# Six Euler steps of a normalised two-convolution block with DCT branch

A Trainium2 kernel in raw Bass, and a series of changes to it. Each change is traced through the code, then its result is given.

Images are worked in groups of two slots, and each of the six Euler steps runs four convolution phases (three in LAST) that TensorE accumulates in PSUM pairs. ScalarE evacuates the pairs and applies the normalisation with ReLU. VectorE gathers statistics, splits activations into a high and a low part for the next convolution and updates the state in `euler`. GpSimd raises variances to the power -0.5, patches the wrap and seam rows and normalises half images; in MID steps one half image of the next group also passes through the DCT on TensorE, ScalarE and VectorE. The order between the engines, and much of the order within one, comes from explicit semaphore counts, computed from the group, step, phase and pair.

## The inputs

The reference program's inputs, by name, type and shape:

~~~text
x: float32 [16, 32, 112, 112]
L1_conv_gn1_w: float32 [32]
L1_conv_gn1_b: float32 [32]
L1_conv_conv1_w: float32 [32, 33, 3, 3]
L1_conv_conv1_b: float32 [32]
L1_conv_gn2_w: float32 [32]
L1_conv_gn2_b: float32 [32]
L1_conv_conv2_w: float32 [32, 33, 3, 3]
L1_conv_conv2_b: float32 [32]
L1_conv_gn3_w: float32 [32]
L1_conv_gn3_b: float32 [32]
~~~

## The kernel

This version passes the check below. Parts that the changes do not touch are left out, as marked.

~~~python
from contextlib import ExitStack
import numpy as np
import concourse.bass as bass
from concourse import mybir
F32 = mybir.dt.float32
F16 = mybir.dt.float16
BF16 = mybir.dt.bfloat16
I32 = mybir.dt.int32
ALU = mybir.AluOpType
ACT = mybir.ActivationFunctionType
AX_X = mybir.AxisListType.X
RMAX = bass.bass_isa.ReduceOp.max
C = 32
H = 112
NA = H // 2
NB = NA + 1
P = NA + 1
HALF = NA // 2
AROWS = NA + 3
SLOTS = 2
STEPS = 6
DT = 1.0 / STEPS
EPS = 1e-5
R = 7
NP = 4
SEG = R * NA
BANK = 512
CQ = C // 2
NBATCH = CQ // 4
PIECE = CQ * H * H // 128
Z1, Z2, Y, IZ, IY, X0 = range(6)
MID, FOUR, FIVE, LAST_MID, LAST = range(5)
STATS = {
# ... lines 34 to 39 left out
POSTS = {
# ... lines 41 to 46 left out
PRES = {MID: [(Z1, 0), (Z1, 1)],
        FOUR: [(Z1, 0), (Z1, 1), (IZ, 0)],
        FIVE: [(Z1, 0), (IZ, 1), (Z1, 1)],
        LAST_MID: [(Z1, 0), (Z1, 1)],
        LAST: [(Z1, 0), (Z1, 1)]}
NPOST = 4
NHALF_STEPS = 11
MEAN, E2, MS, ES, CYZ, VAR, VE, RSTD, SC, BI, T1, T2 = range(12)
NCOV = 4
HI_ACT, HI_DVE = 10, 6
G1, B1, G2, B2, G3, B3, CB1, CB2 = range(8)
LO_ROW = 32
PHASES = (("X", 0), ("X", 1), ("Y", 0), ("X", 2), ("Y", 1), ("X", 3), ("Y", 2), ("Y", 3))
PAIR_BANKS = ((0, 1, 2, 0), (1, 2, 0, 1), (2, 0, 1, 2), (2, 0, 1, 2))
PAIR_LAG = ((3, 3, 3, 3), (3, 3, 3, 3), (3, 3, 3, 3), (1, 4, 4, 3))
TOP, BOTTOM, COLUMN = 0, NA, 2 * NA
RIM = 2 * NA + R + 1
def dct_matrix():
    k = np.arange(H)[:, None].astype(np.float64)
    m = np.arange(H)[None, :].astype(np.float64)
    d = np.cos(np.pi * (2.0 * m + 1.0) * k / (2.0 * H))
    scale = np.full((H, 1), np.sqrt(2.0 / H))
    scale[0, 0] = np.sqrt(1.0 / H)
    return (scale * d).astype(np.float32)
def constants():
# ... lines 72 to 107 left out
def build(nc, x, wt, w0, par, dct_c, mats_c, coef_c, ind_c, x1d, yd, out):
    B = x.shape[0]
    GROUPS = B // SLOTS
    NHALF = 2 * B
    HALVES = 2 * SLOTS
    with ExitStack() as ctx:
        def sb(name, shape, dt=F32):
            return ctx.enter_context(nc.sbuf_tensor(name, shape, dt))
        def pb(name, banks=1):
            return ctx.enter_context(nc.psum_tensor(name, [128, banks * BANK], F32))
        def sem(name):
            return ctx.enter_context(nc.semaphore(name))
# ... lines 120 to 144 left out
        FIRST, SECOND = (xs[:], xn[:], x1s[:], bn0[:], m0[:]), (xsb, xnb, x1b, bn0b[:], m0b[:])
# ... lines 146 to 180 left out
        bn_done = sem("bn_done")
        pre_done = sem("pre_done")
        stat_done = sem("stat_done")
        stat_read = sem("stat_read")
        post_done = sem("post_done")
        pow_done = sem("pow_done")
        r_done = sem("r_done")
        hi_act = sem("hi_act")
        hi_dve = sem("hi_dve")
        cov_done = sem("cov_done")
        yz_done = sem("yz_done")
        lo_done = sem("lo_done")
        wrap_copied = sem("wrap_copied")
        seam_copied = sem("seam_copied")
        fix_done = sem("fix_done")
        sp_gate = sem("sp_gate")
        bias_set = sem("bias_set")
        dve_gate = sem("dve_gate")
        pool_gate = sem("pool_gate")
# ... lines 200 to 230 left out
        out_tail = sem("out_tail")
        def conv_at(g, s, phase):
            return 1 + 4 * (STEPS * g + s) + phase
        def events_before(table, first, g, s, kind):
# ... lines 235 to 239 left out
            return first + (4 * mid + four + five) * g + in_group
        def stats_before(g, s, kind):
            return events_before(STATS, HALVES + 2 * SLOTS, g, s, kind)
        def posts_before(g, s, kind):
# ... lines 244 to 246 left out
        def first_place(n):
            return n - SLOTS
# ... lines 249 to 273 left out
        def part_rows(t, k):
            return part(t, k).rearrange("p n (i j) -> p n i j", j=NA)
# ... lines 276 to 285 left out
        def _(sp):
# ... lines 287 to 348 left out
            LG = GROUPS - 1
# ... lines 350 to 363 left out
            with sp.Fori(0, HALVES) as s:
                last_piece(LG, LG * HALVES + s)
            sp.wait_ge(sq_done, 2 * NP * STEPS * LG + 3)
            for slot in range(SLOTS):
                sp.wait_ge(y_new[slot], 16 * GROUPS)
# ... lines 369 to 393 left out
        def _(pool):
            def rsqrt(slot, kind, n):
                at = Y if kind == IY else kind
                pool.wait_ge(post_done, NPOST * n + 2)
                nc.gpsimd.tensor_tensor(col(small, slot, at, RSTD), col(small, slot, at, VE),
                                        half[:, 0:1], ALU.pow).then_inc(pow_done, 1)
            def wrap_rows(slot, c, wraps, pows):
                def row(q, i):
                    return hb[slot][q * C:(q + 1) * C, :, i * P + 1:i * P + 1 + NA]
                pool.wait_ge(pow_done, pows)
                pool.wait_ge(lo_done, NP * c + 1)
                pool.sem_inc(pool_gate, 1)
                nc.gpsimd.tensor_copy(row(0, NA), row(0, 0)).then_inc(wrap_copied, 1)
                pool.wait_ge(wrap_copied, 3 * wraps + 1)
                pool.sem_inc(pool_gate, 1)
                nc.gpsimd.tensor_copy(row(2, NA), row(2, 0)).then_inc(wrap_copied, 1)
                pool.wait_ge(wrap_copied, 3 * wraps + 2)
                pool.sem_inc(pool_gate, 1)
                nc.gpsimd.memset(row(0, 0), 0.0).then_inc(wrap_copied, 1)
                pool.wait_ge(wrap_copied, 3 * wraps + 3)
                pool.sem_inc(pool_gate, 1)
                nc.gpsimd.memset(row(2, 0), 0.0).then_inc(fix_done, 1)
                pool.wait_ge(fix_done, c + 1)
            def seam(slot, c, seams, pows):
                def row(p, idx):
                    return ha[slot][p * 64:(p + 1) * 64, :, idx * P + 1:idx * P + 1 + NA]
                pool.wait_ge(pow_done, pows)
                pool.wait_ge(lo_done, NP * c + 1)
                pool.sem_inc(pool_gate, 1)
                nc.gpsimd.tensor_copy(row(0, HALF + 1), row(1, HALF + 2)).then_inc(seam_copied, 1)
                pool.wait_ge(seam_copied, seams + 1)
                pool.sem_inc(pool_gate, 1)
                nc.gpsimd.tensor_copy(row(1, HALF + 1), row(0, HALF + 2)).then_inc(fix_done, 1)
                pool.wait_ge(fix_done, c + 1)
            def per_channel(v):
                return v.rearrange("p (c o) -> p c o", o=1).broadcast_to([H, CQ, H])
            def half_rsqrt(n, m):
                pool.wait_ge(s_m0, NHALF_STEPS * (n + 1))
                nc.gpsimd.tensor_tensor(m[:, 4, 0:CQ], m[:, 3, CQ:2 * CQ], half[0:H, :], ALU.pow).then_inc(pow0, 1)
            def normalise_half(n):
                pool.wait_ge(pow0, n + 1)
                nc.gpsimd.tensor_tensor(m0[:, 6, CQ:2 * CQ], m0[:, 6, 0:CQ], m0[:, 4, 0:CQ], ALU.mult
                                        ).then_inc(s_nb, 1)
                pool.wait_ge(s_nb, n - HALVES + 1)
                pool.sem_inc(pool_gate, 1)
                for c in range(CQ):
                    last = nc.gpsimd.tensor_scalar(xn[:, c, :], xs[:, c, :], m0[:, 4, c:c + 1],
                                                   m0[:, 6, CQ + c:CQ + c + 1], ALU.mult, ALU.add)
                last.then_inc(xn_done, 1)
            def setup():
                for slot in range(SLOTS):
                    pool.memset(ha[slot][:].bitcast(F32), 0.0).then_inc(pool_set, 1)
                    pool.memset(hb[slot][:].bitcast(F32), 0.0).then_inc(pool_set, 1)
                pool.wait_ge(s_max, 1)
                for conv in range(2):
                    nc.gpsimd.partition_all_reduce(epsc[:, conv:conv + 1], small[:, 0, conv, 0:1], 128, RMAX
                                                   ).then_inc(pool_set, 1)
            pool.memset(half[:], -0.5).then_inc(pool_set, 1)
            pool.wait_ge(pool_set, 1)
            for image in range(SLOTS):
                half_rsqrt(2 * image, m0)
                nc.gpsimd.tensor_tensor(xn[:], xs[:], per_channel(m0[:, 2, 0:CQ]), ALU.subtract).then_inc(s_xn, 1)
                half_rsqrt(2 * image + 1, m0b)
                pool.wait_ge(s_xn, 2 * image + 1)
                nc.gpsimd.tensor_tensor(xn[:], xn[:], per_channel(m0[:, 4, 0:CQ]), ALU.mult).then_inc(s_xn, 1)
                if image == 0:
                    setup()
# ... lines 461 to 465 left out
            rsqrt(1, IY, 3)
            seam(1, 1, 1, 4)
            def step(g, s, kind):
                first = posts_before(g, s, kind)
                def rsqrt_of(what, slot):
                    n = first + POSTS[kind].index((what, slot))
                    rsqrt(slot, what, n)
                    return n + 1
                fixes = 2 * (STEPS * g + s)
                pows = rsqrt_of(Z1, 0)
                wrap_rows(0, conv_at(g, s, 1), fixes, pows)
                if kind == FIVE:
                    rsqrt_of(IZ, 1)
                pows = rsqrt_of(Z1, 1)
                wrap_rows(1, conv_at(g, s, 2), fixes + 1, pows)
                if kind == MID:
                    half_rsqrt(HALVES * (g + 1) + s, m0)
                    normalise_half(HALVES * (g + 1) + s)
                if kind == FIVE:
                    rsqrt_of(IY, 0)
                rsqrt_of(Z2, 0)
                if kind == LAST:
                    rsqrt_of(Z2, 1)
                    return
                pows = rsqrt_of(*((IY, 1) if kind == FIVE else (Y, 0)))
                seam(0, conv_at(g, s, 3), fixes + 2, pows)
                pows = rsqrt_of(Z2, 1)
                if kind != FIVE:
                    pows = rsqrt_of(Y, 1)
                seam(1, conv_at(g, s, 4), fixes + 3, pows)
                if kind == FOUR:
                    rsqrt_of(IZ, 0)
            with pool.Fori(0, GROUPS - 1) as g:
                with pool.Fori(0, HALVES) as s:
                    step(g, s, MID)
# ... lines 501 to 510 left out
        def _(act):
            def set_bias(conv, t, n):
# ... lines 513 to 519 left out
                act.wait_ge(bias_set, 2 * n + 2)
            def evacuate(slot, conv, phase, k, c):
                act.wait_ge(pair_done, NP * c + k + 1)
                at = 2 * BANK * PAIR_BANKS[phase][k]
                def move(dst, src, parts=slice(0, 128), **more):
                    return nc.scalar.activation(dst, src, ACT.Identity, bias=bias_now[parts, conv:conv + 1], **more)
                pair = cps[:, at:at + 2 * BANK].rearrange("p (n m) -> p n m", n=2)[:, :, 0:SEG]
                if conv == 1:
                    move(part(z[slot], k), pair, accum_out=zsum[:, slot, k, 0:1]).then_inc(evac_done, 1)
                    return
                if k == 0:
                    move(z[slot][:, 0:NA], cps[:, at:at + NA])
                    pair = cps[:, at + NA:at + 2 * BANK - NA].rearrange("p (n m) -> p n m", n=2)[:, :, 0:SEG]
                if k == NP - 1:
                    last = at + BANK + (R - 1) * NA
                    move(z[slot][0:32, 0:NA], cps[0:32, last:last + NA], slice(0, 32))
                    move(z[slot][64:96, 0:NA], cps[64:96, last:last + NA], slice(64, 96)).then_inc(row_done, 1)
                move(part(z[slot][:, NA:NB * NA], k), pair).then_inc(evac_done, 1)
            def squares(slot, k, c, n):
                act.wait_ge(evac_done, NP * c + k + 1)
                act.wait_ge(sq_done, n + 1)
                nc.scalar.activation(unread_z[:, k % 2], part(z[slot], k), ACT.Square,
                                     accum_out=zsum[:, slot, k, 1:2]).then_inc(sq_done, 1)
            def activate(slot, kind, k, hi=True):
                src = {Z1: z, Y: y, IY: xa}[kind][slot]
                coefs = dict(bias=col(small, slot, kind, BI), scale=col(small, slot, kind, SC))
                if hi:
                    dst = (hb_rows if kind == Z1 else ha_rows)(slot, 0, k)
                    nc.scalar.activation(dst, part_rows(src, k), ACT.Relu, **coefs).then_inc(hi_act, 1)
                nc.scalar.activation(part(z[slot], k), part(src, k), ACT.Relu, **coefs).then_inc(r_done, 1)
            def start_state(slot, n, post):
                act.wait_ge(post_done, post)
                nc.scalar.activation(xa[slot][:], xa[slot][:], ACT.Identity, bias=col(small, slot, IZ, BI),
                                     scale=col(small, slot, IZ, SC), accum_out=isum[:, slot, 0:1]
                                     ).then_inc(y0_done, 1)
            def start_squares(slot, n, adds=None):
                act.wait_ge(y0_done, n + 1)
                act.wait_ge(isq_done, n + 1)
# ... lines 558 to 563 left out
            def batch_copy(b, n, src):
                act.wait_ge(t_done, n + 1)
                nc.scalar.copy(ts[:, b % 2, :, :].rearrange("p c k -> p (c k)"), src[0:H, 0:4 * H]
                               ).then_inc(ts_done, 1)
# ... lines 568 to 588 left out
            def step(g, s, kind):
# ... lines 590 to 595 left out
                def final_state(slot, k):
                    act.wait_ge(yup_done, yup + NP * slot + 2 * k + 2)
                    act.wait_ge(post_done, posted(Z2, slot))
                    v = y[slot][:].rearrange("p (n m) -> p n m", n=2)[:, :, 2 * k * SEG:2 * (k + 1) * SEG]
                    nc.scalar.activation(v, v, ACT.Identity, bias=last_shift[:, slot:slot + 1]).then_inc(fin_done, 1)
                def state_part(slot, k, hi):
                    act.wait_ge(yup_done, yup + NP * slot + k + 1)
                    what = IY if kind == FIVE else Y
                    act.wait_ge(post_done, posted(what, slot))
                    activate(slot, what, k, hi)
# ... lines 606 to 660 left out
                    final_state(1, 0)
                    final_state(1, 1)
                    return
                c = conv_at(g, s, 3)
                def copied(b):
                    if kind == MID:
                        batch_copy(b, NBATCH * hn + b, dps)
                copied(0)
                evacuate(0, 0, 3, 0, c)
                state_part(1, 0, True)
                copied(1)
                state_part(1, 1, True)
                evacuate(0, 0, 3, 1, c)
                copied(2)
                state_part(1, 2, True)
                evacuate(0, 0, 3, 2, c)
                copied(3)
                evacuate(0, 0, 3, 3, c)
                state_part(1, 3, True)
                if kind == FIVE:
                    final_state(1, 0)
                    final_state(1, 1)
            with act.Fori(0, GROUPS - 1) as g:
                with act.Fori(0, HALVES) as s:
                    step(g, s, MID)
                step(g, 4, FOUR)
                step(g, 5, FIVE)
            with act.Fori(0, STEPS - 1) as s:
# ... lines 689 to 691 left out
        def _(dve):
# ... lines 693 to 783 left out
            def finish_setup():
                for slot in range(SLOTS):
                    go(nc.vector.tensor_copy(shift[:, slot:slot + 1], gb[:, 5:6]))
                settled()
                nc.vector.tensor_copy(epsc[:], gb[:, 6:8]).then_inc(set_done, 1)
# ... lines 789 to 793 left out
            def pre(slot, kind, groups, n):
# ... lines 795 to 799 left out
                nc.vector.scalar_tensor_tensor(out=col(small, slot, kind, E2), in0=col(small, slot, kind, MEAN),
                                               scalar=col(small, slot, kind, MEAN), in1=col(small, slot, kind, E2),
                                               op0=ALU.mult, op1=ALU.add).then_inc(pre_done, 1)
            def post(slot, kind, ev, n, last=False, meanwhile=None):
                done = NPOST * n
                at = Y if kind == IY else kind
                eps = {Z1: gb[:, 6:7], Z2: gb[:, 7:8]}.get(kind, EPS)
                gamma = {Z1: gb[:, 2:3], Z2: gb[:, 4:5], IY: gb[:, 0:1], IZ: 1.0}[kind]
                beta = {Z1: gb[:, 3:4], Z2: shift[:, slot:slot + 1], IY: gb[:, 1:2], IZ: zero[:, 0:1]}[kind]
                bias = col(small, slot, kind, BI)
                if kind == Z2:
                    bias = last_shift[:, slot:slot + 1]
                dve.wait_ge(stat_done, ev + 1)
                if kind == Z2:
                    nc.vector.tensor_reduce(col(small, slot, kind, MS, 3),
                                            sps[:, 0:3 * NP].rearrange("p (k n) -> p n k", n=3), AX_X, ALU.add
                                            ).then_inc(stat_read, 1)
                else:
                    nc.vector.tensor_copy(col(small, slot, at, MS, 2), sps[:, 0:2]).then_inc(stat_read, 1)
                dve.wait_ge(stat_read, ev + 2)
                nc.vector.scalar_tensor_tensor(out=col(small, slot, at, VAR), in0=col(small, slot, at, MS),
                                               scalar=col(small, slot, at, MS), in1=col(small, slot, at, ES),
                                               op0=ALU.mult, op1=ALU.subtract, reverse1=True).then_inc(post_done, 1)
                dve.wait_ge(post_done, done + 1)
                nc.vector.tensor_scalar(col(small, slot, at, VE), col(small, slot, at, VAR), 0.0, eps,
                                        ALU.max, ALU.add).then_inc(post_done, 1)
                if meanwhile:
                    meanwhile()
                dve.wait_ge(pow_done, n + 1)
                nc.vector.tensor_scalar(col(small, slot, kind, SC), col(small, slot, at, RSTD), gamma, None,
                                        ALU.mult).then_inc(post_done, 1)
                dve.wait_ge(post_done, done + 3)
                nc.vector.scalar_tensor_tensor(out=bias, in0=col(small, slot, at, MS),
                                               scalar=col(small, slot, kind, SC), in1=beta,
                                               op0=ALU.mult, op1=ALU.subtract, reverse1=True).then_inc(post_done, 1)
            def post_state(slot, ev, n, covs, meanwhile):
                done, mine = NPOST * n, NCOV * covs
                a, v = (lambda k, w=1: col(small, slot, Z2, k, w)), (lambda k: col(small, slot, Y, k))
                alpha = a(SC)
                dve.wait_ge(stat_done, ev + 1)
                nc.vector.tensor_reduce(a(MS, 3), sps[:, 0:3 * NP].rearrange("p (k n) -> p n k", n=3), AX_X, ALU.add
                                        ).then_inc(stat_read, 1)
                dve.wait_ge(stat_read, ev + 2)
                nc.vector.scalar_tensor_tensor(out=a(VAR), in0=a(MS), scalar=a(MS), in1=a(ES),
                                               op0=ALU.mult, op1=ALU.subtract, reverse1=True).then_inc(post_done, 1)
                dve.wait_ge(post_done, done + 1)
                nc.vector.tensor_scalar(a(VE), a(VAR), 0.0, gb[:, 7:8], ALU.max, ALU.add).then_inc(post_done, 1)
                nc.vector.tensor_scalar(a(T1), a(MS), 2.0, None, ALU.mult).then_inc(cov_done, 1)
                dve.wait_ge(cov_done, mine + 1)
                nc.vector.scalar_tensor_tensor(out=a(T2), in0=a(T1), scalar=v(MS), in1=a(CYZ),
                                               op0=ALU.mult, op1=ALU.subtract, reverse1=True).then_inc(cov_done, 1)
                dve.wait_ge(pow_done, n + 1)
                nc.vector.tensor_scalar(alpha, a(RSTD), gb[:, 4:5], None, ALU.mult).then_inc(post_done, 1)
                dve.wait_ge(post_done, done + 3)
                dve.wait_ge(cov_done, mine + 2)
                nc.vector.scalar_tensor_tensor(out=a(T1), in0=a(VAR), scalar=alpha, in1=a(T2),
                                               op0=ALU.mult, op1=ALU.add).then_inc(post_done, 1)
                dve.wait_ge(post_done, done + 4)
                nc.vector.scalar_tensor_tensor(out=v(VAR), in0=a(T1), scalar=alpha, in1=v(VAR),
                                               op0=ALU.mult, op1=ALU.add).then_inc(post_done, 1)
                dve.wait_ge(post_done, done + NPOST + 1)
                nc.vector.tensor_scalar(v(VE), v(VAR), 0.0, EPS, ALU.max, ALU.add).then_inc(post_done, 1)
                nc.vector.scalar_tensor_tensor(out=shift[:, slot:slot + 1], in0=a(MS), scalar=alpha,
                                               in1=shift[:, slot:slot + 1], op0=ALU.mult, op1=ALU.subtract,
                                               reverse1=True).then_inc(cov_done, 1)
                nc.vector.scalar_tensor_tensor(out=v(MS), in0=a(MS), scalar=alpha, in1=v(MS),
                                               op0=ALU.mult, op1=ALU.add).then_inc(cov_done, 1)
                meanwhile()
                dve.wait_ge(pow_done, n + 2)
                nc.vector.tensor_scalar(v(SC), v(RSTD), gb[:, 0:1], None, ALU.mult).then_inc(post_done, 1)
                dve.wait_ge(post_done, done + NPOST + 3)
                dve.wait_ge(cov_done, mine + 4)
                nc.vector.scalar_tensor_tensor(out=v(BI), in0=v(MS), scalar=v(SC), in1=gb[:, 1:2],
                                               op0=ALU.mult, op1=ALU.subtract, reverse1=True).then_inc(post_done, 1)
            def split(slot, conv, k, c, hi_by_act=None, hi_by_dve=None):
                lo, hi = (ha_rows, hb_rows)[conv](slot, 1, k), (ha_rows, hb_rows)[conv](slot, 0, k)
                src = part_rows(z[slot], k)
                dve.wait_ge(r_done, NP * c + k + 1)
                if hi_by_act is None:
                    nc.vector.tensor_copy(hi, src).then_inc(hi_dve, 1)
                    dve.wait_ge(hi_dve, hi_by_dve + 1)
                else:
                    dve.wait_ge(hi_act, hi_by_act + 1)
                nc.vector.tensor_tensor(lo, src, hi, ALU.subtract).then_inc(lo_done, 1)
            def euler(slot, k):
                nc.vector.scalar_tensor_tensor(out=part(y[slot], k), in0=part(z[slot], k),
                                               scalar=col(small, slot, Z2, SC), in1=part(y[slot], k),
                                               op0=ALU.mult, op1=ALU.add).then_inc(yup_done, 1)
            def products(slot, k, c, n):
                dve.wait_ge(evac_done, NP * c + k + 1)
                dve.wait_ge(yz_done, n + 1)
                nc.vector.scalar_tensor_tensor(out=unread_yz[:, k % 2], in0=part(z[slot], k), scalar=2.0,
                                               in1=part(y[slot], k), op0=ALU.mult, op1=ALU.mult,
                                               accum_out=zsum[:, slot, k, 2:3]).then_inc(yz_done, 1)
            def last_add(n):
                dve.wait_ge(fin_in, 32 * n + 32)
                o = fin[:, 2, :].rearrange("p (n j r) -> p n r j", j=NA, r=2)
                a = fin[:, 0, :].rearrange("p (n r j) -> p n r j", j=NA, r=2)
                b = fin[:, 1, :].rearrange("p (n r j) -> p n r j", j=NA, r=2)
                nc.vector.tensor_tensor(o, a, b, ALU.add).then_inc(add_done, 1)
            def pair_stats(slot, k, c, conv1s=0):
                dve.wait_ge(evac_done, NP * c + k + 1)
                for n in range(2):
                    at = NA + SEG * k + n * HALF * NA
                    m = SEG - NA * (k == NP - 1 and n == 1)
                    nc.vector.bn_stats(bn[slot][:, 2 * k + n, :], z[slot][:, at:at + m])
                if k == NP - 1:
                    dve.wait_ge(row_done, conv1s + 1)
                    nc.vector.bn_stats(bn[slot][:, 2 * NP, :], z[slot][:, 0:NA]).then_inc(bn_done, 1)
            def start_stats(slot, n, tiles):
                if tiles[0] == 0:
                    dve.wait_ge(xa_in[slot], 128 * n + 128)
                for k in tiles:
                    ins = nc.vector.bn_stats(bni[slot][:, k, :], xa[slot][:, k * 448:(k + 1) * 448])
                if tiles[-1] == 6:
                    ins.then_inc(ibn_done, 1)
# ... lines 916 to 921 left out
            def half_pre(n, buffers=FIRST):
# ... lines 923 to 934 left out
                nc.vector.scalar_tensor_tensor(out=m0[:, 0, CQ:2 * CQ], in0=m0[:, 1, 0:CQ], scalar=2.0 / H,
                                               in1=m0[:, 5, CQ:2 * CQ], op0=ALU.mult, op1=ALU.add).then_inc(s_m0, 1)
            def half_post(n, ev, buffers=FIRST):
                m0 = buffers[4]
                b = NHALF_STEPS * n
                dve.wait_ge(stat_done, ev + 1)
                nc.vector.tensor_copy(m0[:, 2, :], sps[0:H, 0:2 * CQ]).then_inc(stat_read, 1)
                dve.wait_ge(stat_read, ev + 2)
                nc.vector.tensor_tensor(m0[:, 3, 0:CQ], m0[:, 2, 0:CQ], m0[:, 2, 0:CQ], ALU.mult).then_inc(s_m0, 1)
                nc.vector.tensor_scalar(m0[:, 6, 0:CQ], m0[:, 2, 0:CQ], -1.0, None, ALU.mult).then_inc(s_m0, 1)
                dve.wait_ge(s_m0, b + 9)
                nc.vector.tensor_tensor(m0[:, 4, CQ:2 * CQ], m0[:, 2, CQ:2 * CQ], m0[:, 3, 0:CQ], ALU.subtract
                                        ).then_inc(s_m0, 1)
                dve.wait_ge(s_m0, b + 10)
                nc.vector.tensor_scalar(m0[:, 3, CQ:2 * CQ], m0[:, 4, CQ:2 * CQ], 0.0, EPS, ALU.max, ALU.add
                                        ).then_inc(s_m0, 1)
            def half_add(b, n, src, buffers=FIRST):
                dve.wait_ge(xp_done, n + 1)
                xs, _, x1s = buffers[:3]
                xv = xs[:, 4 * b:4 * b + 4, :].rearrange("p c (j r) -> p c r j", r=2)
                nc.vector.tensor_tensor(x1s[:, 4 * b:4 * b + 4], src[0:H, 0:4 * H].rearrange(
                    "p (c r j) -> p c r j", c=4, r=2), xv, ALU.add).then_inc(x1_done, 1)
# ... lines 957 to 984 left out
                            if NBATCH * k + b < 7:
                                start_stats(0, 0, (NBATCH * k + b,))
                        half_add(b, NBATCH * (2 * image + k) + b, xps0, buffers)
            dve.wait_ge(ibn_done, 1)
            pre(0, IZ, 7, 0)
            post(0, IZ, HALVES, 0)
            finish_setup()
            post(0, IY, HALVES + 1, 1)
            for k in range(NP):
                split(0, 0, k, 0, None, k)
            pair_stats(0, 0, 0)
            pair_stats(0, 1, 0)
            start_stats(1, 0, range(7))
            dve.wait_ge(ibn_done, 2)
            pre(1, IZ, 7, 1)
            post(1, IZ, HALVES + 2, 2)
            pair_stats(0, 2, 0)
            pair_stats(0, 3, 0)
            post(1, IY, HALVES + 3, 3)
            for k in range(NP):
                split(1, 0, k, 1, None, NP + k)
            def step(g, s, kind, adds=False):
                u = STEPS * g + s
                hn = HALVES * (g + 1) + s
                yz = 2 * NP * (5 * g + s)
                keeps = kind not in (FIVE, LAST)
                def pre_of(what, slot, groups):
                    pre(slot, what, groups, pres_before(g, s, kind) + PRES[kind].index((what, slot)))
                def post_of(what, slot, meanwhile=None):
                    post(slot, what, stats_before(g, s, kind) + STATS[kind].index((what, slot)),
                         posts_before(g, s, kind) + POSTS[kind].index((what, slot)), meanwhile=meanwhile)
                def stats_of(phase, k):
                    pair_stats((1, None, None, 0)[phase], k, conv_at(g, s, phase), 1 + 2 * u + (phase == 3))
                def products_of(phase, k):
                    if keeps:
                        products(phase - 1, k, conv_at(g, s, phase), yz + NP * (phase - 1) + k)
                def split_for(phase, k):
                    slot, conv = ((1, 0), (0, 1), (1, 1), (0, 0), (1, 0))[phase]
                    by_act = by_dve = None
                    if phase == 1:
                        by_act = HI_ACT * u + k
                    elif phase == 2:
                        by_dve = 2 * NP + HI_DVE * u + k
                    elif phase == 3 and k < 2:
                        by_dve = 2 * NP + HI_DVE * u + NP + k
                    elif phase == 3:
                        by_act = HI_ACT * u + NP + k - 2
                    else:
                        by_act = HI_ACT * u + NP + 2 + k
                    split(slot, conv, k, conv_at(g, s, phase), by_act, by_dve)
                def update(slot, meanwhile):
                    if keeps:
                        post_state(slot, stats_before(g, s, kind) + STATS[kind].index((Z2, slot)),
                                   posts_before(g, s, kind) + POSTS[kind].index((Z2, slot)),
                                   2 * (5 * g + s) + slot, meanwhile)
                        return
                    post_of(Z2, slot)
                    dve.wait_ge(post_done, NPOST * (posts_before(g, s, kind) + POSTS[kind].index((Z2, slot)) + 1))
                    if kind == FIVE:
                        nc.vector.tensor_copy(shift[:, slot:slot + 1], gb[:, 5:6]).then_inc(shift_set, 1)
                    meanwhile()
# ... lines 1046 to 1053 left out
                if kind == MID:
                    dve.wait_ge(xs_in, 16 * first_place(hn) + 16)
                    half_stats(range(0, 4))
                split_for(1, 1)
# ... lines 1058 to 1069 left out
                if kind == MID:
                    half_stats(range(12, CQ))
                    half_pre(hn)
                dve.wait_ge(y_new[0], 16 * (g + 1))
                dve.wait_ge(y_new[1], 16 * (g + 1))
                products_of(1, 0)
                split_for(2, 0)
                split_for(2, 1)
                products_of(1, 1)
                if kind == MID:
                    half_post(hn, stats_before(g, s, kind) + STATS[MID].index((X0, 0)))
                if kind == FIVE:
                    post_of(IY, 0)
                if kind == FOUR:
                    start_stats(0, g + 1, (0, 1, 2))
                split_for(2, 2)
                if kind == FOUR:
                    start_stats(0, g + 1, (3, 4, 5, 6))
                    dve.wait_ge(ibn_done, SLOTS * (g + 1) + 1)
                    pre_of(IZ, 0, 7)
                products_of(1, 2)
                split_for(2, 3)
                products_of(1, 3)
                update(0, lambda: euler(0, 0))
                euler(0, 1)
                euler(0, 2)
                if kind == LAST:
                    euler(0, 3)
                    update(1, lambda: euler(1, 0))
                    for k in (1, 2, 3):
                        euler(1, k)
# ... lines 1101 to 1108 left out
                    post_of(IY, 1)
                products_of(2, 2)
                products_of(2, 3)
                split_for(3, 3)
                def added(b):
                    if kind == MID:
                        if b == 0:
                            dve.wait_ge(x1_out, 16 * first_place(hn) + 16)
                        half_add(b, NBATCH * hn + b, dps)
                update(1, lambda: euler(1, 0))
                euler(1, 1)
                euler(1, 2)
                added(0)
                stats_of(3, 0)
                split_for(4, 0)
                euler(1, 3)
                added(1)
                split_for(4, 1)
                stats_of(3, 1)
                added(2)
                split_for(4, 2)
                if kind == MID:
                    with dve.If(g > 0):
                        last_add(g * HALVES + s)
                if adds:
                    last_add(g * HALVES + s)
                stats_of(3, 2)
                added(3)
                stats_of(3, 3)
                split_for(4, 3)
                if kind == FOUR:
                    post_of(IZ, 0)
                    start_stats(1, g + 1, range(7))
            with dve.Fori(0, GROUPS - 1) as g:
                with dve.Fori(0, HALVES) as s:
                    step(g, s, MID)
                step(g, 4, FOUR)
                step(g, 5, FIVE)
            with dve.Fori(0, HALVES) as s:
# ... lines 1148 to 1155 left out
        def _(pe):
# ... lines 1157 to 1167 left out
            def pair_tiles(conv, k):
# ... lines 1169 to 1171 left out
                return (R * k, R, R * k + HALF, R, 0)
            def conv_phase(slot, conv, c, bank, what, k, between, ready):
                w = (w1, w2)[conv]
                h = (ha, hb)[conv][slot]
# ... lines 1176 to 1231 left out
            def convolve(slot, conv, phase, c, sets, between=None, first=False):
                between = between or {}
                for i, (what, k) in enumerate(PHASES):
                    def ready():
                        if what == "Y":
                            pe.wait_ge(cross_done, NP * c + k + 1)
                            return
                        pe.wait_ge(lo_done, NP * c + min(k + 2, NP))
                        if k == 0:
                            pe.wait_ge(bias_set, 2 * sets)
                            if conv == 1:
                                pe.wait_ge(fix_done, c + 1)
                        if k == NP - 1 and conv == 0:
                            pe.wait_ge(fix_done, c + 1)
                        if not first:
                            pe.wait_ge(evac_done, NP * c + k + 1 - PAIR_LAG[phase][k])
                        elif k == NP - 1:
                            pe.wait_ge(evac_done, 1)
                        elif k == 2:
                            pe.wait_ge(x1_done, NBATCH * HALVES + 1)
                    conv_phase(slot, conv, c, PAIR_BANKS[phase][k], what, k,
                               {n: e for (j, n), e in between.items() if j == i}, ready)
                for (j, n), e in between.items():
                    if j == len(PHASES):
                        e()
            def statistics(slot, kind, ev, wait, value):
# ... lines 1258 to 1267 left out
                last.then_inc(stat_done, 1)
            def half_mean(n, ev, m0=m0):
                pe.wait_ge(stat_read, ev + 1)
                pe.wait_ge(s_m0, NHALF_STEPS * n + 7)
                pe.matmul(sps[0:H, 0:2 * CQ], mats[0:H, 2, 0:H], m0[:, 0, :], start=True, stop=True
                          ).then_inc(stat_done, 1)
            def dct_rows(b, n, dst, xn=xn):
# ... lines 1275 to 1277 left out
                last.then_inc(t_done, 1)
            def dct_columns(b, n, dst):
                pe.wait_ge(ts_done, n + 2)
                for c in range(4):
                    last = pe.matmul(dst[0:H, c * H:(c + 1) * H], ts[:, b % 2, c, :], dct[:, 1, :],
                                     start=True, stop=True)
                last.then_inc(xp_done, 1)
# ... lines 1285 to 1304 left out
            def step(g, s, kind):
                sq = 2 * NP * (STEPS * g + s)
                yz = 2 * NP * (5 * g + s)
                hn = HALVES * (g + 1) + s
                sets = 1 + 2 * (STEPS * g + s)
                def statistics_of(what, slot):
                    if what in (Z1, IZ):
                        wait, value = pre_done, 2 * (pres_before(g, s, kind) + PRES[kind].index((what, slot)) + 1)
                    elif what == IY:
                        wait, value = isq_done, SLOTS * (g + 1) + slot + 2
                    else:
                        if kind not in (FIVE, LAST):
                            pe.wait_ge(yz_done, yz + NP * (slot + 1) + 2)
                        wait, value = sq_done, sq + NP * (slot + 1) + 2
                    statistics(slot, what, stats_before(g, s, kind) + STATS[kind].index((what, slot)), wait, value)
                def rows_of(b):
                    pe.wait_ge(x1_done, NBATCH * hn + b + 1)
                    if b == 0:
                        pe.wait_ge(xn_done, hn - HALVES + 1)
                    dct_rows(b, NBATCH * hn + b, dps)
                between = {(1, 8): lambda: statistics_of(Z1, 0)}
                if kind == FIVE:
                    between[5, 0] = lambda: statistics_of(IZ, 1)
                convolve(1, 0, 0, conv_at(g, s, 0), sets, between)
                between = {(1, 8): lambda: statistics_of(Z1, 1)}
                if kind == MID:
                    between[3, 0] = lambda: half_mean(hn, stats_before(g, s, kind) + STATS[MID].index((X0, 0)))
                if kind == FIVE:
                    between[5, 0] = lambda: statistics_of(IY, 0)
                convolve(0, 1, 1, conv_at(g, s, 1), sets + 1, between)
                between = {(1, 3): lambda: statistics_of(Z2, 0)}
                if kind == FIVE:
                    between[6, 0] = lambda: statistics_of(IY, 1)
                convolve(1, 1, 2, conv_at(g, s, 2), sets + 1, between)
                if kind == LAST:
                    statistics_of(Z2, 1)
                    return
                between = {(1, 3): lambda: statistics_of(Z2, 1)}
                if kind == MID:
                    for b in range(NBATCH):
                        between[1 + 2 * b, 0] = lambda b=b: rows_of(b)
                        between[2 + 2 * b, 0] = lambda b=b: dct_columns(b, NBATCH * hn + b, dps)
                if kind == FOUR:
                    between[8, 0] = lambda: statistics_of(IZ, 0)
                convolve(0, 0, 3, conv_at(g, s, 3), sets + 2, between)
            with pe.Fori(0, GROUPS - 1) as g:
                with pe.Fori(0, HALVES) as s:
                    step(g, s, MID)
                step(g, 4, FOUR)
                step(g, 5, FIVE)
            with pe.Fori(0, STEPS - 1) as s:
                step(GROUPS - 1, s, LAST_MID)
            step(GROUPS - 1, 5, LAST)
def kernel(**inputs):
# ... lines 1359 to 1365 left out
    wt = _np.concatenate([_np.tile(v[1:].reshape(C, 9 * C), (4, 1)) for v in w], axis=1)
    w0 = _np.zeros((128, 256), _np.float32)
    w0[0:9] = _np.concatenate([_np.tile(v[0].reshape(9, C), (1, 4)) for v in w], axis=1)
    par = _np.tile(_np.stack([inputs[pre + k] for k in (
# ... lines 1370 to 1375 left out
    for name, a in arrays.items():
        a = _np.ascontiguousarray(a)
        feed[f"in_{name}_dram"] = a
        aps.append(nc.dram_tensor(f"in_{name}_dram", a.shape, _mybir.dt.from_np(a.dtype), kind="ExternalInput").ap())
    B = x.shape[0]
    x1d = nc.dram_tensor("x1_dram", (B, C, H, 2, NA), _mybir.dt.float32, kind="Internal").ap()
    yd = nc.dram_tensor("y_dram", (B, C, H, 2, NA), _mybir.dt.float32, kind="Internal").ap()
    out = nc.dram_tensor("out_0_dram", x.shape, _mybir.dt.float32, kind="ExternalOutput").ap()
# ... lines 1384 to 1387 left out
~~~

## The check

Each version is built for the chip and then run in the instruction-level simulator with its race detector on. The run must end, and the outputs must be finite and agree with the reference within bounds. A version can fail by a data race (a PSUM bank conflict among them), a semaphore race, a deadlock, NaN or inf, wrong values, a read of memory that it has not written, or a refusal by the build. The simulator fills memory that was never written with NaN and refuses most reads of bytes that still belong to an earlier tile.

## Change 1, to the kernel above

~~~diff
--- before.py
+++ after.py
@@ -53,7 +53,7 @@
 NHALF_STEPS = 11
 MEAN, E2, MS, ES, CYZ, VAR, VE, RSTD, SC, BI, T1, T2 = range(12)
 NCOV = 4
-HI_ACT, HI_DVE = 10, 6
+HI_ACT, HI_POOL = 10, 6
 G1, B1, G2, B2, G3, B3, CB1, CB2 = range(8)
 LO_ROW = 32
 PHASES = (("X", 0), ("X", 1), ("Y", 0), ("X", 2), ("Y", 1), ("X", 3), ("Y", 2), ("Y", 3))
@@ -187,6 +187,7 @@
         r_done = sem("r_done")
         hi_act = sem("hi_act")
         hi_dve = sem("hi_dve")
+        hi_pool = sem("hi_pool")
         cov_done = sem("cov_done")
         yz_done = sem("yz_done")
         lo_done = sem("lo_done")
@@ -425,6 +426,11 @@
                 pool.sem_inc(pool_gate, 1)
                 nc.gpsimd.tensor_copy(row(1, HALF + 1), row(0, HALF + 2)).then_inc(fix_done, 1)
                 pool.wait_ge(fix_done, c + 1)
+            def cast(slot, conv, k, c, n):
+                pool.wait_ge(r_done, NP * c + k + 1)
+                pool.sem_inc(pool_gate, 1)
+                nc.gpsimd.tensor_copy((ha_rows, hb_rows)[conv](slot, 0, k), part_rows(z[slot], k)).then_inc(hi_pool, 1)
+                pool.wait_ge(hi_pool, n + 1)
             def per_channel(v):
                 return v.rearrange("p (c o) -> p c o", o=1).broadcast_to([H, CQ, H])
             def half_rsqrt(n, m):
@@ -472,12 +478,16 @@
                     rsqrt(slot, what, n)
                     return n + 1
                 fixes = 2 * (STEPS * g + s)
+                casts = HI_POOL * (STEPS * g + s)
                 pows = rsqrt_of(Z1, 0)
                 wrap_rows(0, conv_at(g, s, 1), fixes, pows)
                 if kind == FIVE:
                     rsqrt_of(IZ, 1)
                 pows = rsqrt_of(Z1, 1)
+                cast(1, 1, 0, conv_at(g, s, 2), casts)
                 wrap_rows(1, conv_at(g, s, 2), fixes + 1, pows)
+                for k in (1, 2, 3):
+                    cast(1, 1, k, conv_at(g, s, 2), casts + k)
                 if kind == MID:
                     half_rsqrt(HALVES * (g + 1) + s, m0)
                     normalise_half(HALVES * (g + 1) + s)
@@ -487,7 +497,12 @@
                 if kind == LAST:
                     rsqrt_of(Z2, 1)
                     return
-                pows = rsqrt_of(*((IY, 1) if kind == FIVE else (Y, 0)))
+                if kind != FIVE:
+                    pows = rsqrt_of(Y, 0)
+                cast(0, 0, 0, conv_at(g, s, 3), casts + NP + 0)
+                cast(0, 0, 1, conv_at(g, s, 3), casts + NP + 1)
+                if kind == FIVE:
+                    pows = rsqrt_of(IY, 1)
                 seam(0, conv_at(g, s, 3), fixes + 2, pows)
                 pows = rsqrt_of(Z2, 1)
                 if kind != FIVE:
@@ -871,11 +886,13 @@
                 dve.wait_ge(cov_done, mine + 4)
                 nc.vector.scalar_tensor_tensor(out=v(BI), in0=v(MS), scalar=v(SC), in1=gb[:, 1:2],
                                                op0=ALU.mult, op1=ALU.subtract, reverse1=True).then_inc(post_done, 1)
-            def split(slot, conv, k, c, hi_by_act=None, hi_by_dve=None):
+            def split(slot, conv, k, c, hi_by_act=None, hi_by_pool=None, hi_by_dve=None):
                 lo, hi = (ha_rows, hb_rows)[conv](slot, 1, k), (ha_rows, hb_rows)[conv](slot, 0, k)
                 src = part_rows(z[slot], k)
                 dve.wait_ge(r_done, NP * c + k + 1)
-                if hi_by_act is None:
+                if hi_by_pool is not None:
+                    dve.wait_ge(hi_pool, hi_by_pool + 1)
+                elif hi_by_act is None:
                     nc.vector.tensor_copy(hi, src).then_inc(hi_dve, 1)
                     dve.wait_ge(hi_dve, hi_by_dve + 1)
                 else:
@@ -991,7 +1008,7 @@
             finish_setup()
             post(0, IY, HALVES + 1, 1)
             for k in range(NP):
-                split(0, 0, k, 0, None, k)
+                split(0, 0, k, 0, None, None, k)
             pair_stats(0, 0, 0)
             pair_stats(0, 1, 0)
             start_stats(1, 0, range(7))
@@ -1002,7 +1019,7 @@
             pair_stats(0, 3, 0)
             post(1, IY, HALVES + 3, 3)
             for k in range(NP):
-                split(1, 0, k, 1, None, NP + k)
+                split(1, 0, k, 1, None, None, NP + k)
             def step(g, s, kind, adds=False):
                 u = STEPS * g + s
                 hn = HALVES * (g + 1) + s
@@ -1020,18 +1037,18 @@
                         products(phase - 1, k, conv_at(g, s, phase), yz + NP * (phase - 1) + k)
                 def split_for(phase, k):
                     slot, conv = ((1, 0), (0, 1), (1, 1), (0, 0), (1, 0))[phase]
-                    by_act = by_dve = None
+                    by_act = by_pool = None
                     if phase == 1:
                         by_act = HI_ACT * u + k
                     elif phase == 2:
-                        by_dve = 2 * NP + HI_DVE * u + k
+                        by_pool = HI_POOL * u + k
                     elif phase == 3 and k < 2:
-                        by_dve = 2 * NP + HI_DVE * u + NP + k
+                        by_pool = HI_POOL * u + NP + k
                     elif phase == 3:
                         by_act = HI_ACT * u + NP + k - 2
                     else:
                         by_act = HI_ACT * u + NP + 2 + k
-                    split(slot, conv, k, conv_at(g, s, phase), by_act, by_dve)
+                    split(slot, conv, k, conv_at(g, s, phase), by_act, by_pool)
                 def update(slot, meanwhile):
                     if keeps:
                         post_state(slot, stats_before(g, s, kind) + STATS[kind].index((Z2, slot)),
~~~

The change moves the high-half copies that `split` made on VectorE in phases 2 and 3 to a new GpSimd function `cast`, counted by `hi_pool`. Two things are to be checked: whether each `cast` writes `ha` or `hb` only after the earlier readers of those rows have finished, and whether its place among the `rsqrt_of`, `wrap_rows` and `seam` calls leaves every wait reachable in each kind of step.

Pool runs `rsqrt_of(Z1, 1)` before the phase-2 casts into `hb[1]` and `rsqrt_of(Z2, 0)` before the phase-3 casts into `ha[0]`. Both wait for a `post_done` that VectorE gives after `stat_done`, and TensorE issues those statistics behind the previous step's convolution of the same buffer. The Trainium skill's page "TensorE: Matmul & The Clock Gate" has matmuls complete in program order, so the old rows are read. `pool.wait_ge(hi_pool, n + 1)` keeps `seam`, which copies across partition halves, behind each cast.

A step has 4 + 2 = `HI_POOL` casts, against waits at `HI_POOL * u + k + 1` and `HI_POOL * u + NP + k + 1`. `cast(1, 1, 0, ...)` precedes slot 1's `wrap_rows`, whose `lo_done` needs it. In MID, `half_rsqrt` follows all four casts, and `half_post` stands behind splits needing two. For phase 3, `state_part` needs `euler(0, k)` and the post of `Y`, or `IY` in FIVE, whose `rsqrt_of` came earlier. VectorE's lines from `post_of(IY, 1)` on hold no phase-3 split but `split_for(3, 3)`, so `rsqrt_of(IY, 1)` can follow the casts.

Verdict: it passes the check.

Result: the version passed the check.

## Change 2, to the kernel above

~~~diff
--- before.py
+++ after.py
@@ -59,6 +59,7 @@
 PHASES = (("X", 0), ("X", 1), ("Y", 0), ("X", 2), ("Y", 1), ("X", 3), ("Y", 2), ("Y", 3))
 PAIR_BANKS = ((0, 1, 2, 0), (1, 2, 0, 1), (2, 0, 1, 2), (2, 0, 1, 2))
 PAIR_LAG = ((3, 3, 3, 3), (3, 3, 3, 3), (3, 3, 3, 3), (1, 4, 4, 3))
+DCT_ROUNDS = (((1, 0), (1, 9)), ((3, 2), (3, 10)), ((5, 0), (5, 8)), ((6, 4), (8, 0)))
 TOP, BOTTOM, COLUMN = 0, NA, 2 * NA
 RIM = 2 * NA + R + 1
 def dct_matrix():
@@ -480,7 +481,6 @@
                 wrap_rows(1, conv_at(g, s, 2), fixes + 1, pows)
                 if kind == MID:
                     half_rsqrt(HALVES * (g + 1) + s, m0)
-                    normalise_half(HALVES * (g + 1) + s)
                 if kind == FIVE:
                     rsqrt_of(IY, 0)
                 rsqrt_of(Z2, 0)
@@ -488,6 +488,8 @@
                     rsqrt_of(Z2, 1)
                     return
                 pows = rsqrt_of(*((IY, 1) if kind == FIVE else (Y, 0)))
+                if kind == MID:
+                    normalise_half(HALVES * (g + 1) + s)
                 seam(0, conv_at(g, s, 3), fixes + 2, pows)
                 pows = rsqrt_of(Z2, 1)
                 if kind != FIVE:
@@ -667,16 +669,16 @@
                         batch_copy(b, NBATCH * hn + b, dps)
                 copied(0)
                 evacuate(0, 0, 3, 0, c)
+                copied(1)
                 state_part(1, 0, True)
-                copied(1)
                 state_part(1, 1, True)
                 evacuate(0, 0, 3, 1, c)
                 copied(2)
                 state_part(1, 2, True)
+                state_part(1, 3, True)
+                copied(3)
                 evacuate(0, 0, 3, 2, c)
-                copied(3)
                 evacuate(0, 0, 3, 3, c)
-                state_part(1, 3, True)
                 if kind == FIVE:
                     final_state(1, 0)
                     final_state(1, 1)
@@ -1076,8 +1078,6 @@
                 split_for(2, 0)
                 split_for(2, 1)
                 products_of(1, 1)
-                if kind == MID:
-                    half_post(hn, stats_before(g, s, kind) + STATS[MID].index((X0, 0)))
                 if kind == FIVE:
                     post_of(IY, 0)
                 if kind == FOUR:
@@ -1088,6 +1088,8 @@
                     dve.wait_ge(ibn_done, SLOTS * (g + 1) + 1)
                     pre_of(IZ, 0, 7)
                 products_of(1, 2)
+                if kind == MID:
+                    half_post(hn, stats_before(g, s, kind) + STATS[MID].index((X0, 0)))
                 split_for(2, 3)
                 products_of(1, 3)
                 update(0, lambda: euler(0, 0))
@@ -1115,27 +1117,28 @@
                         if b == 0:
                             dve.wait_ge(x1_out, 16 * first_place(hn) + 16)
                         half_add(b, NBATCH * hn + b, dps)
-                update(1, lambda: euler(1, 0))
+                update(1, (lambda: added(0)) if kind == MID else lambda: euler(1, 0))
+                if kind == MID:
+                    euler(1, 0)
+                stats_of(3, 0)
                 euler(1, 1)
+                split_for(4, 0)
+                added(1)
                 euler(1, 2)
-                added(0)
-                stats_of(3, 0)
-                split_for(4, 0)
-                euler(1, 3)
-                added(1)
                 split_for(4, 1)
                 stats_of(3, 1)
-                added(2)
+                euler(1, 3)
                 split_for(4, 2)
                 if kind == MID:
                     with dve.If(g > 0):
                         last_add(g * HALVES + s)
                 if adds:
                     last_add(g * HALVES + s)
+                added(2)
+                split_for(4, 3)
                 stats_of(3, 2)
+                stats_of(3, 3)
                 added(3)
-                stats_of(3, 3)
-                split_for(4, 3)
                 if kind == FOUR:
                     post_of(IZ, 0)
                     start_stats(1, g + 1, range(7))
@@ -1328,22 +1331,22 @@
                 convolve(1, 0, 0, conv_at(g, s, 0), sets, between)
                 between = {(1, 8): lambda: statistics_of(Z1, 1)}
                 if kind == MID:
-                    between[3, 0] = lambda: half_mean(hn, stats_before(g, s, kind) + STATS[MID].index((X0, 0)))
+                    between[6, 0] = lambda: half_mean(hn, stats_before(g, s, kind) + STATS[MID].index((X0, 0)))
                 if kind == FIVE:
                     between[5, 0] = lambda: statistics_of(IY, 0)
                 convolve(0, 1, 1, conv_at(g, s, 1), sets + 1, between)
-                between = {(1, 3): lambda: statistics_of(Z2, 0)}
+                between = {(1, 8): lambda: statistics_of(Z2, 0)}
                 if kind == FIVE:
                     between[6, 0] = lambda: statistics_of(IY, 1)
                 convolve(1, 1, 2, conv_at(g, s, 2), sets + 1, between)
                 if kind == LAST:
                     statistics_of(Z2, 1)
                     return
-                between = {(1, 3): lambda: statistics_of(Z2, 1)}
+                between = {(1, 5): lambda: statistics_of(Z2, 1)}
                 if kind == MID:
-                    for b in range(NBATCH):
-                        between[1 + 2 * b, 0] = lambda b=b: rows_of(b)
-                        between[2 + 2 * b, 0] = lambda b=b: dct_columns(b, NBATCH * hn + b, dps)
+                    for b, at in enumerate(DCT_ROUNDS):
+                        between[at[0]] = lambda b=b: rows_of(b)
+                        between[at[1]] = lambda b=b: dct_columns(b, NBATCH * hn + b, dps)
                 if kind == FOUR:
                     between[8, 0] = lambda: statistics_of(IZ, 0)
                 convolve(0, 0, 3, conv_at(g, s, 3), sets + 2, between)
~~~

The change reorders the half-image work on four engines: `half_mean`, `half_post`, `normalise_half`, the DCT rounds, and the `euler`, `added` and `split_for` calls. Two things are to be checked: whether Pool's `normalise_half`, now directly before `seam`, is ordered by a wait before whatever relies on its completion, and whether `added(0)` inside `post_state` can get its `xp_done` from the rounds in `DCT_ROUNDS`.

`normalise_half` issues 16 `tensor_scalar` instructions on partitions 0-111. Only the last carries `.then_inc(xn_done, 1)`, and Pool's `step` holds no wait on `xn_done`. In MID the next call is `seam` for slot 0. Its `pool.wait_ge(pow_done, pows)` counts `rsqrt_of(Y, 0)`, which stands in front of the 16. Its `pool.wait_ge(lo_done, NP * c + 1)` counts a VectorE split of `z`, which reads no `xn`. TensorE's `rows_of` waits for `xn_done`, but inside phase 3, behind its own `lo_done` wait.

So the 16 are unordered against `tensor_copy(row(0, HALF + 1), row(1, HALF + 2))`, which moves partitions 64-127 to 0-63 and makes cores touch partitions that others serve. The Trainium skill's "GPSIMD Engine Reference" says consecutive Pool instructions are no barrier between Q7 cores. Two cores may be on partitions 64-79 together.

`added(0)` waits for `dct_columns` at `(1, 9)`, behind `rows_of` at `(1, 0)` and the `Z2` statistics at `(1, 5)`. None needs `euler(1, 0)`, so that place holds. The race lies between `normalise_half` and `seam`.

Verdict: it fails with a data race.

Result: the version failed with a data race.

~~~text
RaceCondition: Serialization hazard (Pool instruction with Q7 core 4 reading SBUF partitions 64-79 then Pool instruction with Q7 core 0 reading SBUF partitions 64-79): the earlier instruction is Pool instruction #60 and engine Pool is only synchronized with Pool instructions through #44 when the current instruction issues; two Q7 cores both reading, or both writing, the same 16 SBUF partitions at the same time can corrupt data and hang the Pool engine (seen on trn2 hardware). Make the Pool engine wait for the earlier instruction's completion before it issues the current one.
Earlier instruction:
[cut]
~~~

## Change 3, to the kernel above

~~~diff
--- before.py
+++ after.py
@@ -59,6 +59,7 @@
 PHASES = (("X", 0), ("X", 1), ("Y", 0), ("X", 2), ("Y", 1), ("X", 3), ("Y", 2), ("Y", 3))
 PAIR_BANKS = ((0, 1, 2, 0), (1, 2, 0, 1), (2, 0, 1, 2), (2, 0, 1, 2))
 PAIR_LAG = ((3, 3, 3, 3), (3, 3, 3, 3), (3, 3, 3, 3), (1, 4, 4, 3))
+DCT_ROUNDS = (((1, 0), (1, 9)), ((3, 2), (3, 10)), ((5, 0), (5, 8)), ((6, 4), (8, 0)))
 TOP, BOTTOM, COLUMN = 0, NA, 2 * NA
 RIM = 2 * NA + R + 1
 def dct_matrix():
@@ -440,6 +441,7 @@
                     last = nc.gpsimd.tensor_scalar(xn[:, c, :], xs[:, c, :], m0[:, 4, c:c + 1],
                                                    m0[:, 6, CQ + c:CQ + c + 1], ALU.mult, ALU.add)
                 last.then_inc(xn_done, 1)
+                pool.wait_ge(xn_done, n - HALVES + 1)
             def setup():
                 for slot in range(SLOTS):
                     pool.memset(ha[slot][:].bitcast(F32), 0.0).then_inc(pool_set, 1)
@@ -480,7 +482,6 @@
                 wrap_rows(1, conv_at(g, s, 2), fixes + 1, pows)
                 if kind == MID:
                     half_rsqrt(HALVES * (g + 1) + s, m0)
-                    normalise_half(HALVES * (g + 1) + s)
                 if kind == FIVE:
                     rsqrt_of(IY, 0)
                 rsqrt_of(Z2, 0)
@@ -488,6 +489,8 @@
                     rsqrt_of(Z2, 1)
                     return
                 pows = rsqrt_of(*((IY, 1) if kind == FIVE else (Y, 0)))
+                if kind == MID:
+                    normalise_half(HALVES * (g + 1) + s)
                 seam(0, conv_at(g, s, 3), fixes + 2, pows)
                 pows = rsqrt_of(Z2, 1)
                 if kind != FIVE:
@@ -667,16 +670,16 @@
                         batch_copy(b, NBATCH * hn + b, dps)
                 copied(0)
                 evacuate(0, 0, 3, 0, c)
+                copied(1)
                 state_part(1, 0, True)
-                copied(1)
                 state_part(1, 1, True)
                 evacuate(0, 0, 3, 1, c)
                 copied(2)
                 state_part(1, 2, True)
+                state_part(1, 3, True)
+                copied(3)
                 evacuate(0, 0, 3, 2, c)
-                copied(3)
                 evacuate(0, 0, 3, 3, c)
-                state_part(1, 3, True)
                 if kind == FIVE:
                     final_state(1, 0)
                     final_state(1, 1)
@@ -1076,8 +1079,6 @@
                 split_for(2, 0)
                 split_for(2, 1)
                 products_of(1, 1)
-                if kind == MID:
-                    half_post(hn, stats_before(g, s, kind) + STATS[MID].index((X0, 0)))
                 if kind == FIVE:
                     post_of(IY, 0)
                 if kind == FOUR:
@@ -1088,6 +1089,8 @@
                     dve.wait_ge(ibn_done, SLOTS * (g + 1) + 1)
                     pre_of(IZ, 0, 7)
                 products_of(1, 2)
+                if kind == MID:
+                    half_post(hn, stats_before(g, s, kind) + STATS[MID].index((X0, 0)))
                 split_for(2, 3)
                 products_of(1, 3)
                 update(0, lambda: euler(0, 0))
@@ -1328,22 +1331,22 @@
                 convolve(1, 0, 0, conv_at(g, s, 0), sets, between)
                 between = {(1, 8): lambda: statistics_of(Z1, 1)}
                 if kind == MID:
-                    between[3, 0] = lambda: half_mean(hn, stats_before(g, s, kind) + STATS[MID].index((X0, 0)))
+                    between[6, 0] = lambda: half_mean(hn, stats_before(g, s, kind) + STATS[MID].index((X0, 0)))
                 if kind == FIVE:
                     between[5, 0] = lambda: statistics_of(IY, 0)
                 convolve(0, 1, 1, conv_at(g, s, 1), sets + 1, between)
-                between = {(1, 3): lambda: statistics_of(Z2, 0)}
+                between = {(1, 8): lambda: statistics_of(Z2, 0)}
                 if kind == FIVE:
                     between[6, 0] = lambda: statistics_of(IY, 1)
                 convolve(1, 1, 2, conv_at(g, s, 2), sets + 1, between)
                 if kind == LAST:
                     statistics_of(Z2, 1)
                     return
-                between = {(1, 3): lambda: statistics_of(Z2, 1)}
+                between = {(1, 5): lambda: statistics_of(Z2, 1)}
                 if kind == MID:
-                    for b in range(NBATCH):
-                        between[1 + 2 * b, 0] = lambda b=b: rows_of(b)
-                        between[2 + 2 * b, 0] = lambda b=b: dct_columns(b, NBATCH * hn + b, dps)
+                    for b, at in enumerate(DCT_ROUNDS):
+                        between[at[0]] = lambda b=b: rows_of(b)
+                        between[at[1]] = lambda b=b: dct_columns(b, NBATCH * hn + b, dps)
                 if kind == FOUR:
                     between[8, 0] = lambda: statistics_of(IZ, 0)
                 convolve(0, 0, 3, conv_at(g, s, 3), sets + 2, between)
~~~

The change moves `half_mean`, `half_post` and `normalise_half` later, spreads the DCT rounds by `DCT_ROUNDS`, and adds a Pool wait on `xn_done`. Two things are to be checked: whether `normalise_half` before `seam` can finish without needing anything that waits behind it on Pool, and whether the new order of `copied`, `state_part` and `evacuate` fits the rounds on TensorE and the `added` calls without a cycle.

`normalise_half` waits for `pow0`, `s_nb` and `xn_done`, all given by Pool itself: by the earlier `half_rsqrt`, by the first `tensor_tensor` and by the last of 16 `tensor_scalar`. `half_rsqrt` needs 11 counts of `s_m0` per half, ending in `half_post` after `products_of(1, 2)`. That needs `half_mean` at `(6, 0)` of phase 1, still between the statistics of `Z1` slot 1 and of `Z2`, so its event number holds. The `xn_done` wait finishes all 16 before `seam` reads across Q7 cores.

On ScalarE `copied(1)` now precedes `state_part(1, 0)`. It needs `rows_of(1)` at `(3, 2)`, hence `added(0)`, which VectorE runs before `split_for(4, 0)`. `copied(2)` needs `rows_of(2)` at `(5, 0)`, hence `added(1)`, whose predecessors need only `state_part(1, 0)` and the first evacuation. `copied(3)` needs `rows_of(3)` at `(6, 4)`, hence `added(2)`; this and all four `euler(1, k)` precede `stats_of(3, 2)`, the first wait on the third evacuation. TensorE's `("X", 3)` asks for `evac_done` at `NP * c + 1`, the first evacuation only. No cycle closes.

Verdict: it passes the check.

Result: the version passed the check.

## Change 4, on top of change 1

~~~diff
--- before.py
+++ after.py
@@ -497,12 +497,9 @@
                 if kind == LAST:
                     rsqrt_of(Z2, 1)
                     return
-                if kind != FIVE:
-                    pows = rsqrt_of(Y, 0)
+                pows = rsqrt_of(*((IY, 1) if kind == FIVE else (Y, 0)))
                 cast(0, 0, 0, conv_at(g, s, 3), casts + NP + 0)
                 cast(0, 0, 1, conv_at(g, s, 3), casts + NP + 1)
-                if kind == FIVE:
-                    pows = rsqrt_of(IY, 1)
                 seam(0, conv_at(g, s, 3), fixes + 2, pows)
                 pows = rsqrt_of(Z2, 1)
                 if kind != FIVE:
~~~

The change makes Pool run `rsqrt_of(IY, 1)` before the two phase-3 casts in FIVE steps, as it already does with `rsqrt_of(Y, 0)` in the others. Two things are to be checked: whether VectorE can reach `post_of(IY, 1)` without first waiting for `hi_pool` from those casts, and whether `pows` still names the `pow_done` count that `seam` needs.

In FIVE, Pool now runs `rsqrt_of(IY, 1)` before `cast(0, 0, 0, ...)`. `rsqrt` waits for `post_done` at `NPOST * n + 2`, which `post_of(IY, 1)` on VectorE must give. From that call to the end of VectorE's step all lines are printed, and of phase 3's splits they hold only `split_for(3, 3)`. The splits of pairs 0 and 1, whose `lo_done` TensorE's phase 3 needs, thus come earlier, and for `k < 2` they wait for `hi_pool`.

Take `g = 0`, `u = 5`. Pool has made 5 * 6 + 4 = 34 casts, and `split_for(3, 0)` waits for 30 + 4 + 0 + 1 = 35. Pool's post is n = 4 of setup + 4 * 6 of MID + 7 of FOUR + 5 of this step = 40, so it waits for 162. `update(0, ...)` left `post_done` at 160. VectorE needs the cast behind Pool's `rsqrt`, and Pool needs the post behind VectorE's split, so neither moves.

`pows` is 41 in either order, the count `seam` needs, but Pool does not reach this step's `seam`.

Verdict: it deadlocks.

Result: the version deadlocked.

~~~text
DeadlockException: Deadlock detected!
simulate(): machine quiescent with 7 timeline(s) still parked — deadlock:
  Core 0: DVE waits for PL, PL waits for DVE.
  The program has branches, so an instruction said to be still to come may never run.
  Core 0: DVE is stuck at I-4275 (TensorTensor, kernel.py:897): hi_pool (Sem120) is 34 and must be >= 35. PL I-579 (TensorCopy, kernel.py:432) adds 1 on each pass of its loop, and PL is stuck in that loop at I-1100; 27 more instructions would add to it.
  Core 0: PL is stuck at I-1100 (TensorTensor, kernel.py:399): post_done (Sem115) is 160 and must be >= 162. DVE I-3046 (TensorScalarPtr, kernel.py:832) adds 1 on each pass of its loop, and DVE is stuck in that loop at I-4275; 143 more instructions would add to it.
[cut]
~~~

## Change 5, on top of change 3

~~~diff
--- before.py
+++ after.py
@@ -1118,27 +1118,28 @@
                         if b == 0:
                             dve.wait_ge(x1_out, 16 * first_place(hn) + 16)
                         half_add(b, NBATCH * hn + b, dps)
-                update(1, lambda: euler(1, 0))
+                update(1, (lambda: added(0)) if kind == MID else lambda: euler(1, 0))
+                if kind == MID:
+                    euler(1, 0)
+                stats_of(3, 0)
                 euler(1, 1)
+                split_for(4, 0)
+                added(1)
                 euler(1, 2)
-                added(0)
-                stats_of(3, 0)
-                split_for(4, 0)
-                euler(1, 3)
-                added(1)
                 split_for(4, 1)
                 stats_of(3, 1)
-                added(2)
+                euler(1, 3)
                 split_for(4, 2)
                 if kind == MID:
                     with dve.If(g > 0):
                         last_add(g * HALVES + s)
                 if adds:
                     last_add(g * HALVES + s)
+                added(2)
+                split_for(4, 3)
                 stats_of(3, 2)
+                stats_of(3, 3)
                 added(3)
-                stats_of(3, 3)
-                split_for(4, 3)
                 if kind == FOUR:
                     post_of(IZ, 0)
                     start_stats(1, g + 1, range(7))
@@ -1331,7 +1332,7 @@
                 convolve(1, 0, 0, conv_at(g, s, 0), sets, between)
                 between = {(1, 8): lambda: statistics_of(Z1, 1)}
                 if kind == MID:
-                    between[6, 0] = lambda: half_mean(hn, stats_before(g, s, kind) + STATS[MID].index((X0, 0)))
+                    between[3, 0] = lambda: half_mean(hn, stats_before(g, s, kind) + STATS[MID].index((X0, 0)))
                 if kind == FIVE:
                     between[5, 0] = lambda: statistics_of(IY, 0)
                 convolve(0, 1, 1, conv_at(g, s, 1), sets + 1, between)
~~~

The change reorders the `added`, `euler`, `stats_of` and `split_for` calls at the end of VectorE's step and puts `half_mean` back at `(3, 0)`. Two things are to be checked: whether `added(0)` inside `post_state` can get `xp_done` before `euler(1, 0)` has run, and whether the means that `half_mean` leaves in `sps` stay intact until the later `half_post` reads them.

`added(0)` waits for `xp_done` from `dct_columns` at `(1, 9)` of phase 3. That needs `copied(0)`, which ScalarE runs before `state_part(1, 0)`, and `rows_of(0)` at `(1, 0)`, which needs Pool's `normalise_half`, placed before `seam`. The `Z2` statistics at `(1, 5)` precede it, and `("X", 1)` asks for `lo_done` at `NP * c + 3`, from splits before `update(1, ...)`. Nothing here reads `yup_done`. `euler(1, 0)` is first needed by `state_part(1, 0)`, behind `copied(1)`, which itself needs `added(0)`. Further on, `added(2)` precedes `stats_of(3, 2)`, so `copied(3)` and the third evacuation can follow; `euler(1, 3)` precedes `split_for(4, 3)`.

`half_mean` at `(3, 0)` of phase 1 writes `sps`. TensorE's next write to it in MID is the `Z2` statistics of slot 0, at `(1, 8)` of phase 2. These wait for `yz_done` of the phase-1 products. `products_of(1, 3)` stands behind `half_post` on VectorE, and `half_post` waits for its own copy of `sps` by `stat_read` at `ev + 2`. The means are read before they can be replaced.

Verdict: it passes the check.

Result: the version passed the check.

## Change 6, to the kernel above

~~~diff
--- before.py
+++ after.py
@@ -1115,27 +1115,28 @@
                         if b == 0:
                             dve.wait_ge(x1_out, 16 * first_place(hn) + 16)
                         half_add(b, NBATCH * hn + b, dps)
-                update(1, lambda: euler(1, 0))
+                update(1, (lambda: added(0)) if kind == MID else lambda: euler(1, 0))
+                if kind == MID:
+                    euler(1, 0)
+                stats_of(3, 0)
                 euler(1, 1)
+                split_for(4, 0)
+                added(1)
                 euler(1, 2)
-                added(0)
-                stats_of(3, 0)
-                split_for(4, 0)
-                euler(1, 3)
-                added(1)
                 split_for(4, 1)
                 stats_of(3, 1)
-                added(2)
+                euler(1, 3)
                 split_for(4, 2)
                 if kind == MID:
                     with dve.If(g > 0):
                         last_add(g * HALVES + s)
                 if adds:
                     last_add(g * HALVES + s)
+                added(2)
+                split_for(4, 3)
                 stats_of(3, 2)
+                stats_of(3, 3)
                 added(3)
-                stats_of(3, 3)
-                split_for(4, 3)
                 if kind == FOUR:
                     post_of(IZ, 0)
                     start_stats(1, g + 1, range(7))
~~~

The change reorders the end of VectorE's step, running `added(0)` inside `post_state` in MID steps and interleaving `euler`, `stats_of`, `split_for` and `added` differently. Two things are to be checked: whether `added(0)` can get `xp_done` while `euler(1, 0)` is still to come, and whether `split_for(4, 3)` ahead of `stats_of(3, 2)` and `added(3)` can get `r_done` from ScalarE's unchanged order.

In MID `meanwhile()` in `post_state` is now `added(0)`, waiting for `xp_done` from `dct_columns` at `(2, 0)` of phase 3. TensorE has issued the `Z2` statistics at `(1, 3)` before that, and `rows_of(0)` stands at `(1, 0)`. ScalarE's `copied(0)` comes ahead of `state_part(1, 0)`, the first reader of `yup_done` there. So `euler(1, 0)` is not needed. It runs once: as `meanwhile` in other kinds, after `update` in MID, and the counts of `yup_done` keep the order k = 0 to 3.

`split_for(4, 3)` needs `r_done` from `state_part(1, 3)`, ScalarE's last call outside FIVE, behind the third evacuation, `copied(3)` and the fourth evacuation. `copied(3)` needs `rows_of(3)` at `(7, 0)`, hence `added(2)`, which VectorE runs just before `split_for(4, 3)`. The evacuations wait for `pair_done` from TensorE, not for `stats_of`. `euler(1, 3)` precedes `split_for(4, 2)`. `dct_columns` of batch 3 at `(8, 0)` serves only `added(3)`, now last. The calls of `split_for(4, k)` and `stats_of(3, k)` each keep their own order, so `lo_done` and `bn_done` count as required.

Verdict: it passes the check.

Result: the version passed the check.
